# A change to a kernel

A Trainium2 kernel in raw Bass. Each change is traced through the code before it is run; then its result is given, and at the end why.

## The inputs

From the reference program:

~~~python
kernel_name = 'mk_flamingo_gated_d1_seqx_r4_0a0707'
~~~

The reference program's inputs, by name, type and shape:

~~~text
x: float32 [4, 1024, 256]
ctx_768: float32 [4, 154, 192]
mask_BxS2_bk0: bool [4, 154]
g_xattn: float32 [1]
g_ffn: float32 [1]
L0_xattn_W_q: float32 [256, 512]
L0_xattn_W_k: float32 [192, 512]
L0_xattn_W_v: float32 [192, 512]
L0_xattn_W_o: float32 [512, 256]
L0_xattn_b_o: float32 [256]
L0_ffn_gate_w: float32 [32, 256]
L0_ffn_e_bias: float32 [32]
L0_ffn_up_w: float32 [32, 128, 256]
L0_ffn_down_w: float32 [32, 256, 128]
L0_ffn_shared_up_w: float32 [512, 256]
L0_ffn_shared_down_w: float32 [256, 512]
~~~

## The kernel

This version passes the check below. Parts that the changes do not touch are left out, as marked.

~~~python
from contextlib import ExitStack
import concourse.bass as bass
from concourse import mybir
F32 = mybir.dt.float32
BF16 = mybir.dt.bfloat16
I32 = mybir.dt.int32
U32 = mybir.dt.uint32
U8 = mybir.dt.uint8
ALU = mybir.AluOpType
ACT = mybir.ActivationFunctionType
AX_X = mybir.AxisListType.X
P = 128
EPS = 1e-5
BIG = 3.0e38
RSQRT_MAGIC = 1597463007.0
ROUTED_SCALE = 2.5
N_TOK, D = 4096, 256
NB, J = 4, 154
NH, DH, INNER = 8, 64, 512
KC, MC = D // P, INNER // P
NE, NG, GE, TOPG, TOPK = 32, 8, 4, 4, 6
NT = N_TOK // P
TB = 4
# ... lines 24 to 47 stand in the diff
DONE = [-(-((TOPK * P * t + NE * (P - 1)) // P) // 2) for t in SEG_END[:-1]]
# ... lines 49 to 52 left out
def flamingo_block(nc, x, ctx_t, mask, g_xattn, g_ffn, w_q, w_k, w_v, w_o, b_o, gate_t, e_bias,
# ... lines 54 to 59 left out
    with ExitStack() as ctx:
        def sb(name, shape, dt):
            return ctx.enter_context(nc.sbuf_tensor(name, shape, dt))
        def sem(name):
# ... lines 64 to 73 stand in the diff
        gate_w = sb("gate_w", [P, KC, NE], F32)
        cst = sb("cst", [P, C_ALL], F32)
        ident = cst[:, C_EYE:C_EYE + P]
# ... lines 77 to 87 left out
        ones_bf = sb("ones_bf", [P, P], BF16)
        pad_row = sb("pad_row", [P, ROW], F32)
        st1 = sb("st1", [P, 4, 6], F32)
        mv1 = sb("mv1", [P, NT, 2], F32)
# ... lines 92 to 97 stand in the diff
        x1t = sb("x1t", [P, KC, P], F32)
        x_n2 = sb("x_n2", [P, 8, ROW], F32)
        mid = sb("mid", [P, 12 * ROW + 2 * 1024], F32)
# ... lines 101 to 112 stand in the diff
        h_t = att[:, 1536:2048].rearrange("p (r n) -> p r n", r=2)
        x2t = [a.rearrange("p (c n) -> p c n", c=KC) for a in (
            hid_0[:, 0:1024], hid_0[:, 1024:2048], mid[:, 0:1024], mid[:, 1024:2048], mid[:, 2048:3072],
            mid[:, 12 * ROW:12 * ROW + 1024], mid[:, 12 * ROW + 1024:12 * ROW + 2048], att[:, 2560:3584])]
# ... lines 117 to 123 stand in the diff
        rsum = sb("rsum", [P, 2, NH], F32)
# ... lines 125 to 133 left out
        hot_g = sb("hot_g", [P, TB, TOPG, NG], F32)
# ... lines 135 to 142 stand in the diff
        run_d = sb("run_d", [P, NE], F32)
# ... lines 144 to 165 left out
        exp_i = sb("exp_i", [1, N_TILES], I32)
# ... lines 167 to 175 stand in the diff
        s_wq = sem("query_output_weights_loaded")
        s_const = sem("constants_loaded")
        s_mrow = sem("mask_row_loaded")
        s_sh = sem("shared_weights_loaded")
        s_we = [sem(f"expert_weights_loaded_{i}") for i in range(3)]
# ... lines 181 to 187 stand in the diff
        s_ma = sem("map_saved_by_act")
        s_mv = sem("map_saved_by_dve")
# ... lines 190 to 196 stand in the diff
        s_pn = sem("prob_ready")
        s_ptp = sem("prob_t_psum")
        s_pt = sem("prob_t")
        s_av = sem("attn_out_psum")
        s_x1 = sem("residual_ready")
        s_xn2 = sem("normed_2")
        s_x2p = sem("normed_2_t_psum")
        s_x2t = sem("normed_2_t")
# ... lines 205 to 207 left out
        s_dn = sem("shared_out_psum")
# ... lines 209 to 215 stand in the diff
        s_rk = sem("rank_psum")
        s_rkr = sem("rank_taken")
        s_slot = sem("slots_ready")
        s_sca = [sem(f"rows_scattered_{i}") for i in range(2)]
        s_cnt = sem("counts_psum")
        s_til = sem("tiles_ready")
        s_cum = sem("tiles_cumulated_psum")
        s_pst = sem("tile_compare_ready")
# ... lines 224 to 239 left out
        s_pl2 = [sem(f"late_parts_loaded_{i}") for i in range(N_LAST)]
# ... lines 241 to 273 stand in the diff
        for g, (kind, b, n) in enumerate(groups):
            first_of.setdefault((kind, b), g)
            last_of[kind, b] = g
        def saved(eng, g):
            return (g + 2) // 2 if eng == 0 else (g + 1) // 2
        @block.sync
        def _(sp):
# ... lines 281 to 290 left out
            for i, (a, b, tiles) in enumerate(((0, EARLY_1, 16), (EARLY_1, EARLY_2, 24), (EARLY_2, NE, 32))):
                sp.wait_ge(s_av, tiles)
                sp.dma_start(w_exp[:, a:b, :], w_moe[:, a:b, :]).then_inc(s_we[i], 16)
            sp.wait_ge(s_end, 1)
            regs = [[sp.alloc_register(f"sp_row_{i}_{j}") for j in range(4)] for i in range(4)]
            for q in range(NE // 4):
                sp.load(regs[q % 4], end_i[0:1, 4 * q:4 * q + 4])
                for j in range(4):
                    at = sp.snap(regs[q % 4][j], min_val=0, max_val=DUMMY)
                    sp.dma_start(rows[bass.ds(at, P), :], pad_row[:]).then_inc(s_zf, 16)
            for i in range(2):
                sp.wait_ge(s_sca[i], 16 * 24 * 4)
            sp.wait_ge(s_zf, 16 * (NE + 1))
            sp.wait_ge(s_row, 1)
            sp.wait_ge(s_up, 4 * 5)
            def load_rows(p):
# ... lines 307 to 311 left out
                for j in range(2):
                    at = sp.snap(regs[p // 2 % 4][p % 2 * 2 + j], min_val=0, max_val=DUMMY + NE * P)
# ... lines 314 to 324 left out
            for i in range(N_LAST):
                sp.dma_start(sums[:, i, :, :].rearrange("p k d -> p (k d)"), part_tiles[NT - N_LAST + i]).then_inc(s_pl2[i], 16)
            for t in range(PART_LOAD[100], NT - N_LAST):
                store(t)
            sp.wait_ge(s_st, 16 * NT)
# ... lines 330 to 356 stand in the diff
                b = t // TB
                pool.wait_ge(s_slot, b + 1)
                for k in range(TOPK):
# ... lines 360 to 368 stand in the diff
                pool.wait_ge(s_ey[p % 2], p // 2 + 1)
# ... lines 370 to 374 left out
        def _(act):
            A = nc.scalar
            act.dma_start(gates[:, 0:1], g_xattn.partition_broadcast(P)).then_inc(s_const, 16)
            act.dma_start(gates[:, 1:2], g_ffn.partition_broadcast(P)).then_inc(s_const, 16)
            act.dma_start(cst[:], consts).then_inc(s_const, 16)
# ... lines 380 to 421 stand in the diff
                    act.wait_ge(s_av, T)
                n = 256 if g == 2 else 512
                A.activation(prob_t[:, 512 * g:512 * g + n], ps[:, 3 + g % 2, 0:n], ACT.Copy).then_inc(s_pt, 1)
# ... lines 425 to 431 stand in the diff
                A.activation(h, h, ACT.Square).then_inc(s_h, 1)
# ... lines 433 to 442 left out
            def save_x2t(b, j):
                act.wait_ge(s_x2p, 2 * b + j + 1)
                if b == NBLK - 1:
                    act.wait_ge(s_av, NT)
                A.activation(x2t[b][:, :, 256 * j:256 * j + 256].rearrange("p c (t n) -> p c t n", t=2),
                             ps[:, 5 - j, :].rearrange("p (t c n) -> p c t n", t=2, c=KC), ACT.Copy).then_inc(s_x2t, 1)
            def logits_exp(b):
                act.wait_ge(s_lg, b + 1)
# ... lines 451 to 472 stand in the diff
# ... lines 473 to 491 left out
            def save_out(p):
# ... lines 493 to 496 left out
                for j in range(2):
                    ins = A.activation(y_sb[:, p % 4, j * D:(j + 1) * D], ps[:, 6, j * D:(j + 1) * D], ACT.Copy,
                                       scale=pair_w[:, p // 2 % 4, j, 0:1])
                ins.then_inc(s_ey[0], 1)
            def load_parts(t):
                if t in (0, *SEG_END):
                    done = DONE[(0, *SEG_END).index(t)]
# ... lines 504 to 524 left out
            for t in range(NT - N_LAST, NT):
                act.wait_ge(s_fin, t + 1)
                act.dma_start(out_tiles[t], x_all[:, t, :]).then_inc(s_st, 16)
# ... lines 528 to 537 stand in the diff
# ... lines 538 to 549 left out
# ... lines 550 to 597 stand in the diff
                V.tensor_reduce(nmax[:, T % 2, h:h + n], ps[:, q, 0:n * J].rearrange("p (a j) -> p a j", a=n),
                                op=ALU.max, axis=AX_X, negate=True).then_inc(s_max, 1)
            def invert(T):
                dve.wait_ge(s_exp, 3 * T + 3)
                V.reciprocal(rsum[:, T % 2, :], esum[:, T % 2, :]).then_inc(s_rs, 1)
            def residual(T):
                dve.wait_ge(s_av, T + 1)
                V.tensor_tensor(x_all[:, T, :], ps[:, 7, 0:D], x_all[:, T, :], ALU.add).then_inc(s_x1, 1)
                dve.drain()
                V.bn_stats(st2[:], x_all[:, T, :])
                dve.drain()
                V.bn_aggr(mv2[:, T % (2 * TB), :], st2[:])
            def norm_out(b):
# ... lines 611 to 619 stand in the diff
                                    ALU.subtract, ALU.mult).then_inc(s_xn2, 1)
            def add_shared(i, h):
                dve.wait_ge(s_dn, 2 * i + h + 1)
# ... lines 623 to 629 left out
            def router_groups(b):
# ... lines 631 to 700 left out
            def rank_taken(b):
                dve.wait_ge(s_rk, b + 1)
                V.tensor_tensor(slot_e[:], ps[:, 5, 0:P].rearrange("p (t e) -> p t e", t=TB),
                                base_e.unsqueeze(1).broadcast_to([P, TB, NE]), ALU.add).then_inc(s_rkr, 1)
            def router_slots(b):
                V.tensor_reduce(run_d[:], sel[:].rearrange("p t e -> p e t"), op=ALU.add, axis=AX_X)
                dve.drain()
                V.tensor_tensor(live, live, run_d[:], ALU.add)
                V.tensor_tensor(picked[:], hot[:], slot_e[:].unsqueeze(2).broadcast_to([P, TB, TOPK, NE]), ALU.mult)
                dve.drain()
                if TB * (b + 1) in SEG_END[:-1]:
                    seg = SEG_END.index(TB * (b + 1)) + 1
                    V.tensor_copy(run[:, seg * NE:(seg + 1) * NE], live)
# ... lines 714 to 726 stand in the diff
                    norm_in(T + 2)
# ... lines 728 to 746 stand in the diff
            router_slots(6)
# ... lines 748 to 844 left out
            for t in range(NT - N_LAST, NT):
# ... lines 846 to 852 left out
                V.tensor_tensor(x_all[:, t, :], ps[:, t % 4, 0:D], x_all[:, t, :], ALU.add).then_inc(s_fin, 1)
        @block.tensor
        def _(pe):
# ... lines 856 to 888 stand in the diff
                    for c in (2 * n, 2 * n + 1):
                        pairs = [m for m, ch in AV if ch == c]
                        for m in pairs:
                            at = P + c * P - 2 * m * J
# ... lines 893 to 936 stand in the diff
                    if c % 4 == 0:
                        pe.wait_ge(s_pt, 3 * T + c // 4 + 1)
                    ins = M(ps[:, 7, 0:D], prob_t[:, c * P:(c + 1) * P], maps_u[b][:, c, :], start=c == 0, stop=c == NCH - 1)
                ins.then_inc(s_av, 1)
            def normed_2_t(b, j):
                pe.wait_ge(s_xn2, TB * b + 2 * j + 2)
                if j == 1:
                    pe.wait_ge(s_pt, 3 * min(TB * b + 6, NT))
                elif b >= 1:
                    pe.wait_ge(s_rkr, b)
                for i in range(2):
                    T = TB * b + 2 * j + i
                    for c in range(KC):
                        ins = nc.tensor.transpose(ps[:, 5 - j, i * 256 + c * P:i * 256 + (c + 1) * P],
                                                  normed(T)[:, c * P:(c + 1) * P], ident)
                ins.then_inc(s_x2p, 1)
            def logits(b):
                pe.wait_ge(s_x2t, 2 * b + 2)
                for i in range(TB):
                    for c in range(KC):
                        ins = M(ps[:, 5, i * NE:(i + 1) * NE], x2t[b][:, c, i * P:(i + 1) * P], gate_w[:, c, :],
                                start=c == 0, stop=c == KC - 1, skip_group_check=True)
                ins.then_inc(s_lg, 1)
            def ranks(b):
                pe.wait_ge(s_sel, b + 1)
                if b >= 1:
                    pe.wait_ge(s_slot, b)
                o = ps[:, 5, 0:P].rearrange("p (t e) -> p t e", t=TB)
                M(o, tri_bf[:], sel[:], start=True, stop=False, skip_group_check=True)
                M(o, ones_bf[:], live.unsqueeze(1).broadcast_to([P, TB, NE]), start=False, stop=False, skip_group_check=True)
                for i in range(TB - 1):
                    ins = M(o[:, i + 1:TB, :], ones_bf[:], sel[:, i:i + 1, :].broadcast_to([P, TB - 1 - i, NE]),
                            start=False, stop=i == TB - 2, skip_group_check=True)
                ins.then_inc(s_rk, 1)
# ... lines 971 to 980 stand in the diff
                    ins = M(ps[:, s, :], up_sh[:, c, s, :], x2t[i][:, c, :], start=c == 0, stop=c == KC - 1)
                ins.then_inc(s_up, 1)
            def down(i):
# ... lines 984 to 990 stand in the diff
# ... lines 991 to 993 left out
                    ins.then_inc(s_dn, 1)
# ... lines 995 to 1001 left out
            def down_late(t):
                if t % TB == 0:
                    pe.wait_ge(s_h, t + TB)
                if t > TB * GAP:
                    pe.wait_ge(s_acc2, t - TB * GAP)
                for s in range(4):
# ... lines 1008 to 1032 stand in the diff
            normed_2_t(7, 1)
# ... lines 1034 to 1053 left out
            M(ps[:, 5, 256:256 + N_TILES], exp_m[:], inside, start=True, stop=True, skip_group_check=True).then_inc(s_tab, 1)
            for s in range(4):
                up(4, s)
            down(3)
# ... lines 1058 to 1064 stand in the diff
            regs = [[pe.alloc_register(f"pe_exp_{i}_{j}") for j in range(4)] for i in range(2)]
# ... lines 1066 to 1133 left out
def kernel(x, ctx_768, mask_BxS2_bk0, g_xattn, g_ffn, L0_xattn_W_q, L0_xattn_W_k, L0_xattn_W_v, L0_xattn_W_o,
# ... lines 1135 to 1140 left out
    shape = x.shape
    f32 = np.float32
    def by_rows(a, chunks):
        a = np.asarray(a, f32)
# ... lines 1145 to 1150 stand in the diff
    sup = np.asarray(L0_ffn_shared_up_w).reshape(4, P, KC, P).transpose(3, 2, 0, 1).reshape(P, -1)
# ... lines 1152 to 1163 left out
    arrays = {
        "x": x.reshape(-1, D),
# ... lines 1166 to 1172 stand in the diff
        "w_sh": np.concatenate([sup, sdn], axis=1),
# ... lines 1174 to 1186 left out
~~~

## The check

Each version is built for the chip and then run in the instruction-level simulator with its race detector on. The run must end, and the outputs must be finite and agree with the reference within bounds. A version can fail by a data race, a semaphore race, a deadlock, NaN or inf, wrong values, a read of memory that it has not written, or a refusal by the build. The simulator fills memory that was never written with NaN and refuses most reads of bytes that still belong to an earlier tile.

## Change 1, to the kernel above

~~~diff
--- before.py
+++ after.py
@@ -24,24 +24,28 @@
 NBLK = NT // TB
 HJ = NH * J
 NCH = -(-HJ // P)
-BANK_H = (3, 3, 2)
-BANK_0 = (0, 3, 6)
-MAP_HEADS = ([(0, 0), (2, 0), (4, 0)], [(1, 0), (3, 0), (5, 0)], [(6, 0), (6, 1)], [(7, 0), (7, 1)],
-             [(0, 1), (2, 1), (4, 1)], [(1, 1), (3, 1), (5, 1)])
+BANK_H = (3, 2, 3)
+BANK_0 = (0, 3, 5)
+HALVES = ((0, 5), (1, 6), (2, 4), (3, 7))
 REGION = N_TOK + P
 N_TILES = 224
 N_PAIRS = N_TILES // 2
 DUMMY = NE * REGION
 WIN = P + 2 * J + P
-MAP_A, MAP_U = KC * HJ, NCH * D
-MAP = MAP_A + MAP_U
-EARLY_1 = 19
+U_SIZE, K_SIZE = NCH * D, MC * NB * J
+K_AT = NB * U_SIZE
+Q_AT = K_AT + K_SIZE
+PROB_AT = Q_AT + MC * P
+TAIL = NE * 512
+RING_BANKS = (0, 1, 2, 3, 4, 5, 7)
+FIRST_Q = 31
+EARLY_1 = 10
 AV = [(m, c) for m in range(MC) for c in range(NCH) if c * P < (2 * m + 2) * J and (c + 1) * P > 2 * m * J]
 C_EYE, C_IOTA, C_BASE, C_TRI, C_CUM, C_TILE, C_EXP, C_SEG, C_PAD, C_DST = 0, 128, 160, 192, 320, 448, 672, 673, 674, 675
 C_ALL = C_DST + TB * TOPK
 R_ID, R_W, R_TO, R_BASE, ROW = D, D + TOPK, D + 2 * TOPK, D + 3 * TOPK, D + 3 * TOPK + 2
-EARLY_2 = 29
-GAP = 6
+EARLY_2 = 15
+GAP = 7
 NSEG = 4
 ROW_0 = DUMMY - TOPK * N_TOK
 SEG_END = (12, 20, 28, NT)
@@ -64,10 +68,11 @@
             return ctx.enter_context(nc.semaphore(name))
         ps = ctx.enter_context(nc.psum_tensor("ps", [P, 8, 512], F32))
         x_all = sb("x_all", [P, NT, D], F32)
-        big = sb("big", [P, NB * MAP], F32)
-        maps_a = [big[:, b * MAP:b * MAP + MAP_A].rearrange("p (c n) -> p c n", c=KC) for b in range(NB)]
-        maps_u = [big[:, b * MAP + MAP_A:(b + 1) * MAP].rearrange("p (c n) -> p c n", c=NCH) for b in range(NB)]
-        w_exp = big[:, 0:NE * 512].rearrange("p (e n) -> p e n", e=NE)
+        big = sb("big", [P, TAIL + 4 * TB * P + TB * ROW + 560], F32)
+        maps_u = [big[:, b * U_SIZE:(b + 1) * U_SIZE].rearrange("p (c n) -> p c n", c=NCH) for b in range(NB)]
+        k_all = big[:, K_AT:Q_AT].rearrange("p (m n) -> p m n", m=MC)
+        q_t = big[:, Q_AT:PROB_AT].rearrange("p (m n) -> p m n", m=MC)
+        w_exp = big[:, 0:TAIL].rearrange("p (e n) -> p e n", e=NE)
         w_shared = sb("w_shared", [P, 2048], F32)
         up_sh = w_shared[:, 0:1024].rearrange("p (c s n) -> p c s n", c=KC, s=4)
         down_sh = w_shared[:, 1024:2048].rearrange("p (s n) -> p s n", s=4)
@@ -92,6 +97,7 @@
         rstd1 = sb("rstd1", [P, NT], F32)
         nwt = sb("nwt", [P, 3, NT], F32)
         st2 = sb("st2", [P, 6], F32)
+        mask_bf = sb("mask_bf", [P, NB, J], BF16)
         mv2 = sb("mv2", [P, 2 * TB, 2], F32)
         rstd2 = sb("rstd2", [P, TB], F32)
         x_n1 = sb("x_n1", [P, 2, D], F32)
@@ -101,12 +107,12 @@
         ring = mid[:, 0:12 * ROW].rearrange("p (r j d) -> p r j d", r=6, j=2)
         hid = sb("hid", [P, 2, 4, TB * P], F32)
         h_late = hid[:, 1, :, :]
-        h_odd = big[:, NE * 512:NE * 512 + 4 * TB * P].rearrange("p (s n) -> p s n", s=4)
-        h_shared = [h_late, h_odd] * 3 + [h_late] * 2
-        x_n2b = big[:, NE * 512 + 4 * TB * P:NE * 512 + 4 * TB * P + TB * ROW].rearrange("p (t d) -> p t d", t=TB)
+        h_odd = big[:, TAIL:TAIL + 4 * TB * P].rearrange("p (s n) -> p s n", s=4)
+        h_shared = [h_late, h_odd] * 3 + [h_late, h_late]
+        x_n2b = big[:, TAIL + 4 * TB * P:TAIL + 4 * TB * P + TB * ROW].rearrange("p (t d) -> p t d", t=TB)
         hid_0 = hid[:, 0, :, :].rearrange("p s n -> p (s n)")
         att = sb("att", [P, 3 * NCH * P], F32)
-        prob = att[:, 0:2 * NCH * P].rearrange("p (r n) -> p r n", r=2)
+        prob = [att[:, 0:NCH * P], att[:, NCH * P:2 * NCH * P], big[:, PROB_AT:PROB_AT + NCH * P]]
         prob_t = att[:, 2 * NCH * P:3 * NCH * P]
         xt = att[:, 0:1024].rearrange("p (r n) -> p r n", r=2)
         h_tok = att[:, 1024:1536].rearrange("p (r n) -> p r n", r=2)
@@ -117,7 +123,7 @@
         y_sb = hid[:, 0, :, :]
         sums = big[:, 0:N_LAST * TOPK * D].rearrange("p (r k d) -> p r k d", r=N_LAST, k=TOPK)
         parts_sb = [a.rearrange("p (k d) -> p k d", k=TOPK) for a in (
-            big[:, NE * 512:NE * 512 + TOPK * D], big[:, NE * 512 + TOPK * D:NE * 512 + 2 * TOPK * D],
+            big[:, TAIL:TAIL + TOPK * D], big[:, TAIL + TOPK * D:TAIL + 2 * TOPK * D],
             x_n2[:, :, :].rearrange("p t d -> p (t d)")[:, 0:TOPK * D])]
         nmax = sb("nmax", [P, 2, NH], F32)
         esum = sb("esum", [P, 2, NH], F32)
@@ -135,8 +141,7 @@
         masked = sb("masked", [P, TB, NE], F32)
         hot = sb("hot", [P, TB, TOPK, NE], F32)
         picked = sb("picked", [P, TB, TOPK, NE], F32)
-        mask_f = hot[0:1, :, :, :].rearrange("p t k e -> p (t k e)")[:, 0:NB * J].rearrange("p (b j) -> p b j", b=NB)
-        mask_u8 = picked[0:1, :, :, :].rearrange("p t k e -> p (t k e)")[:, 0:NB * J // 4].bitcast(U8).rearrange("p (b j) -> p b j", b=NB)
+        mask_u8 = picked[:, :, :, :].rearrange("p t k e -> p (t k e)")[:, 0:NB * J // 4].bitcast(U8)
         sel = sb("sel", [P, TB, NE], BF16)
         run = sb("run", [P, (NSEG + 1) * NE], BF16)
         live = run[:, NSEG * NE:(NSEG + 1) * NE]
@@ -167,9 +172,8 @@
         end_i = sb("end_i", [1, NE], I32)
         flat = hid[:, :, :, :].rearrange("p a s n -> p (a s n)")
         wk, wv, wq, wo = [flat[:, i * 1024:(i + 1) * 1024].rearrange("p (c n) -> p c n", c=n)
-                          for i, n in enumerate((2, 2, MC, MC))]
+                          for i, n in enumerate((2, 2, KC, MC))]
         ctx_s = prob_t[:, 0:2 * NB * J].rearrange("p (c n) -> p c n", c=2)
-        k_pad = prob[:, :, 0:HJ].rearrange("p b (h j) -> p b h j", h=NH)
         v_pad = mid[:, 0:2 * MC * WIN].rearrange("p (b m w) -> p b m w", b=2, m=MC)
         s_x = [sem(f"x_loaded_{i}") for i in range(4)]
         s_wk = sem("key_value_weights_loaded")
@@ -181,7 +185,6 @@
         s_clr = sem("buffers_cleared")
         s_ready = sem("constants_ready")
         s_tanh = sem("tanh_ready")
-        s_wqc = sem("query_weights_centred")
         s_mask = sem("mask_row_ready")
         s_mfix = sem("maps_completed")
         s_mp = sem("map_psum")
@@ -190,7 +193,10 @@
         s_xn1 = sem("normed_1")
         s_x1p = sem("normed_1_t_psum")
         s_x1t = sem("normed_1_t")
+        s_qp = sem("queries_psum")
+        s_q = sem("queries")
         s_sc = sem("scores_psum")
+        s_half = sem("bank_1_writes_of_row_half")
         s_max = sem("max_ready")
         s_exp = sem("exp_ready")
         s_rs = sem("sum_inverted")
@@ -209,7 +215,6 @@
         s_acc = sem("shared_added")
         s_dn2 = sem("late_shared_out_psum")
         s_acc2 = sem("late_shared_added")
-        s_spare = sem("spare_rows_cleared")
         s_lg = sem("logits_psum")
         s_le = sem("logits_exp")
         s_sel = sem("selection_ready")
@@ -241,33 +246,20 @@
         s_pp = sem("parts_psum")
         s_fin = sem("tile_finished")
         s_st = sem("output_stored")
+        norm_sets = [x_n2[:, 0:TB, :], x_n2[:, TB:2 * TB, :], x_n2b]
         def normed(t):
-            return x_n2[:, t % 8, :] if t < NT - TB else x_n2b[:, t % TB, :]
+            return norm_sets[t // TB % 3][:, t % TB, :]
         def normed_blk(b):
-            return x_n2[:, TB * (b % 2):TB * (b % 2) + TB, :] if b < NBLK - 1 else x_n2b
+            return norm_sets[b % 3]
         block = ctx.enter_context(nc.Block())
         def map_groups():
-            for b in range(NB):
-                if b == 0:
+            for b in range(0, NB, 2):
+                for kind in "kv":
                     for m in range(MC):
-                        yield "k", 0, m
-                    for m in range(MC):
-                        yield "v", 0, m
-                for n in range(6):
-                    yield "a", b, n
-                if b == 1:
-                    for m in range(MC):
-                        yield "k", 1, m
-                for n in range(5):
-                    yield "u", b, n
-                if b == 1:
-                    for m in range(MC):
-                        yield "v", 1, m
-        def map_dst(b, n):
-            maps = maps_a[b].rearrange("p c (h j) -> p c h j", h=NH)
-            if n in (2, 3):
-                return maps[:, :, 6 + n % 2, :]
-            return maps[:, n // 4, n % 2:6:2, :]
+                        yield kind, b // 2, m
+                for i in range(2):
+                    for n in range(5):
+                        yield "u", b + i, n
         groups = list(map_groups())
         first_of = {}
         last_of = {}
@@ -330,27 +322,23 @@
         @block.gpsimd
         def _(pool):
             nc.gpsimd.memset(v_pad[:, :, :, :], 0.0)
-            nc.gpsimd.memset(prob[:, :, :], 0.0)
+            for r in range(3):
+                nc.gpsimd.memset(prob[r][:, HJ:NCH * P], 0.0)
             nc.gpsimd.memset(pad_row[:], 0.0)
-            nc.gpsimd.memset(x_n2[:, :, R_BASE:ROW], 0.0)
+            for r in range(3):
+                nc.gpsimd.memset(norm_sets[r][:, :, R_BASE:ROW], 0.0)
             nc.gpsimd.memset(skip_m[:], 0.0)
             nc.gpsimd.memset(run[:], 0.0)
-            nc.gpsimd.memset(x_n1[:, :, 0:1], 1.0)
             nc.gpsimd.memset(ones_bf[:], 1.0).then_inc(s_clr, 1)
-            pool.wait_ge(s_mask, 1)
             pool.wait_ge(s_ready, 1)
             for b in range(NB):
-                pool.wait_ge(s_ma, saved(0, last_of["a", b]))
-                pool.wait_ge(s_mv, saved(1, last_of["a", b]))
-                nc.gpsimd.tensor_copy(maps_a[b][0:1, 0, :].rearrange("p (h j) -> p h j", h=NH),
-                                      mask_f[:, b:b + 1, :].broadcast_to([1, NH, J]))
                 pool.wait_ge((s_ma, s_mv)[first_of["u", b] % 2], saved(first_of["u", b] % 2, first_of["u", b]))
                 nc.gpsimd.tensor_tensor(maps_u[b][:, 0, :], maps_u[b][:, 0, :], bias_o[:], ALU.add)
                 nc.gpsimd.tensor_tensor(maps_u[b][0:J - P, 1, :], maps_u[b][0:J - P, 1, :], bias_o[0:J - P, :],
                                         ALU.add).then_inc(s_mfix, 1)
             def normalise(T):
                 pool.wait_ge(s_rs, T + 1)
-                p3 = prob[:, T % 2, 0:HJ].rearrange("p (h j) -> p h j", h=NH)
+                p3 = prob[T % 3][:, 0:HJ].rearrange("p (h j) -> p h j", h=NH)
                 nc.gpsimd.tensor_tensor(p3, p3, rsum[:, T % 2, :].unsqueeze(2).broadcast_to([P, NH, J]),
                                         ALU.mult).then_inc(s_pn, 1)
             def scatter(t):
@@ -360,9 +348,9 @@
                     nc.gpsimd.indirect_dma_start(
                         rows, bass.IndirectOffsetOnAxis(ap=slots[:, t, k:k + 1], axis=0), normed(t), None
                     ).then_inc(s_sca[b % 2], 16)
-            for T in range(NT + 10):
-                if T >= 10:
-                    scatter(T - 10)
+            for T in range(NT + 11):
+                if T >= 11:
+                    scatter(T - 11)
                 if T < NT:
                     normalise(T)
             for p in range(N_PAIRS):
@@ -380,42 +368,48 @@
             act.dma_start(bias_o[:], b_o.partition_broadcast(P)).then_inc(s_const, 16)
             act.dma_start(bias_e[:], e_bias.partition_broadcast(P)).then_inc(s_const, 16)
             act.dma_start(gate_w[:], gate_t).then_inc(s_const, 16)
-            act.dma_start(mask_u8, mask.rearrange("(a b) j -> a b j", a=1)).then_inc(s_mrow, 16)
+            act.dma_start(mask_u8, mask.rearrange("b j -> (b j)").partition_broadcast(P)).then_inc(s_mrow, 16)
             act.wait_ge(s_const, 16 * 6)
             A.activation(tanh_g[:], gates[:], ACT.Tanh).then_inc(s_tanh, 1)
             act.drain()
+            def save_x1t(T):
+                act.wait_ge(s_x1p, T + 1)
+                A.activation(x1t[:, :, :].rearrange("p c n -> p (c n)"), ps[:, 6, 0:256], ACT.Copy).then_inc(s_x1t, 1)
+            def save_q(T):
+                act.wait_ge(s_qp, T + 1)
+                A.activation(q_t[:, :, :].rearrange("p m n -> p (m n)"), ps[:, 6, :], ACT.Copy).then_inc(s_q, 1)
             for g, (kind, b, n) in enumerate(groups):
                 if g % 2:
                     continue
-                bank = g % 8
+                bank = RING_BANKS[g % 7]
                 act.wait_ge(s_mp, g + 1)
-                if kind == "a":
-                    src = ps[:, bank, 0:len(MAP_HEADS[n]) * J].rearrange("p (h j) -> p h j", j=J)
-                    A.activation(map_dst(b, n), src, ACT.Copy, scale=DH ** -0.5).then_inc(s_ma, 1)
+                if g == FIRST_Q + 1:
+                    save_x1t(0)
+                if g == FIRST_Q + 3:
+                    save_q(0)
+                if kind == "k":
+                    A.activation(k_all[:, n, 2 * b * J:2 * (b + 1) * J], ps[:, bank, 0:2 * J], ACT.Copy,
+                                 scale=DH ** -0.5).then_inc(s_ma, 1)
                 elif kind == "u":
                     A.activation(maps_u[b][:, 2 * n:2 * n + 2, :].rearrange("p c n -> p (c n)"), ps[:, bank, :],
                                  ACT.Copy, scale=tanh_g[:, 0:1]).then_inc(s_ma, 1)
                 else:
                     if b == 1:
-                        act.wait_ge(s_mp, last_of["a" if kind == "k" else "u", 1] + 1)
+                        act.wait_ge(s_mp, last_of["u", 1] + 1)
                     for i in range(2):
                         r = slice(i * DH, (i + 1) * DH)
                         src = ps[r, bank, 0:2 * J].rearrange("p (b j) -> p b j", b=2)
-                        dst = k_pad[r, :, 2 * n + i, :] if kind == "k" else v_pad[r, :, n, P + i * J:P + (i + 1) * J]
-                        ins = A.activation(dst, src, ACT.Copy)
+                        ins = A.activation(v_pad[r, :, n, P + i * J:P + (i + 1) * J], src, ACT.Copy)
                     ins.then_inc(s_ma, 1)
             def exps(T, q):
                 act.wait_ge(s_max, 3 * T + q + 1)
-                if q == 0 and T >= 2:
-                    act.wait_ge(s_ptp, 3 * T - 3)
+                if q == 0 and T >= 3:
+                    act.wait_ge(s_ptp, 3 * T - 6)
                 for i in range(BANK_H[q]):
                     h = BANK_0[q] + i
-                    ins = A.activation(prob[:, T % 2, h * J:(h + 1) * J], ps[:, q, i * J:(i + 1) * J], ACT.Exp,
+                    ins = A.activation(prob[T % 3][:, h * J:(h + 1) * J], ps[:, q, i * J:(i + 1) * J], ACT.Exp,
                                        bias=nmax[:, T % 2, h:h + 1], accum_out=esum[:, T % 2, h:h + 1])
                 ins.then_inc(s_exp, 1)
-            def save_x1t(T):
-                act.wait_ge(s_x1p, T + 1)
-                A.activation(x1t[:, :, :].rearrange("p c n -> p (c n)"), ps[:, 6, 0:256], ACT.Copy).then_inc(s_x1t, 1)
             def save_prob_t(T, g):
                 act.wait_ge(s_ptp, 3 * T + g + 1)
                 if g == 0 and T >= 1:
@@ -425,7 +419,7 @@
             def hidden(i, s):
                 act.wait_ge(s_up, 4 * i + s + 1)
                 if s == 0 and i >= 2:
-                    act.wait_ge(s_dn, 2 * (i if i == GAP else i - 1))
+                    act.wait_ge(s_dn, 2 * (i - 1))
                 h = h_shared[i][:, s, :]
                 A.activation(h, ps[:, s, :], ACT.Relu).then_inc(s_relu, 1)
                 act.drain()
@@ -451,22 +445,27 @@
                 if b >= 1:
                     act.wait_ge(s_sel, b)
                 A.activation(exp_l[:, :, :].rearrange("p t e -> p (t e)"), ps[:, 5, 0:P], ACT.Exp, scale=-1.0).then_inc(s_le, 1)
-            save_x1t(0)
-            for T in range(NT + 1):
-                if T % 4 == 3 and T >= 7:
-                    logits_exp((T - 7) // 4)
+            for T in range(NT + 2):
                 if T + 1 < NT:
                     save_x1t(T + 1)
-                if T >= 1:
-                    save_prob_t(T - 1, 0)
-                    save_prob_t(T - 1, 1)
-                    save_prob_t(T - 1, 2)
+                if T >= 2:
+                    save_prob_t(T - 2, 0)
                 if T < NT:
-                    for q in range(3):
-                        exps(T, q)
-                if T % 4 == 2 and T >= 6:
-                    save_x2t((T - 6) // 4, 0)
-                    save_x2t((T - 6) // 4, 1)
+                    exps(T, 0)
+                if T >= 2:
+                    save_prob_t(T - 2, 1)
+                    save_prob_t(T - 2, 2)
+                if T < NT:
+                    exps(T, 1)
+                if T % 4 == 0 and T >= 8:
+                    logits_exp((T - 8) // 4)
+                if T + 1 < NT:
+                    save_q(T + 1)
+                if T < NT:
+                    exps(T, 2)
+                if T % 4 == 3 and T >= 7:
+                    save_x2t((T - 7) // 4, 0)
+                    save_x2t((T - 7) // 4, 1)
             for s in range(4):
                 hidden(0, s)
             save_x2t(7, 0)
@@ -528,10 +527,6 @@
         @block.vector
         def _(dve):
             V = nc.vector
-            dve.wait_ge(s_wq, 32)
-            V.tensor_tensor(wq[:, :, 1:D], wq[:, :, 1:D], wq[:, :, 0:1].broadcast_to([P, MC, D - 1]), ALU.subtract)
-            dve.drain()
-            V.memset(wq[:, :, 0:1], 0.0).then_inc(s_wqc, 1)
             def newton(var, y, a, half, tmp):
                 V.tensor_scalar(a, var, EPS, None, ALU.add)
                 V.tensor_scalar(half, var, EPS, -0.5, ALU.add, ALU.mult)
@@ -550,48 +545,55 @@
             dve.wait_ge(s_const, 16 * 6)
             dve.wait_ge(s_tanh, 1)
             dve.wait_ge(s_mrow, 16)
-            V.tensor_scalar(mask_f, mask_u8, -1.0, BIG, ALU.add, ALU.mult).then_inc(s_mask, 1)
+            V.tensor_scalar(mask_bf[:].rearrange("p b j -> p (b j)"), mask_u8, -1.0, BIG / DH, ALU.add, ALU.mult).then_inc(s_mask, 1)
             V.tensor_copy(tri_bf[:], cst[:, C_TRI:C_TRI + P])
             V.tensor_scalar(bias_o[:], bias_o[:], tanh_g[:, 0:1], None, ALU.mult)
             dve.wait_ge(s_clr, 1)
             V.memset(pad_row[:, R_BASE:R_BASE + 1], 1.0)
             V.tensor_copy(exp_m[:], exp_p.broadcast_to([P, P])).then_inc(s_ready, 1)
-            done = 0
+            def stats(t):
+                dve.wait_ge(s_x[t // 8], 16)
+                for i in range(2):
+                    V.bn_stats(st1[:, t % 4 + i, :], x_all[:, t + i, :])
+                dve.drain()
+                for i in range(2):
+                    V.bn_aggr(mv1[:, t + i, :], st1[:, t % 4 + i, :])
+            def norm_in_scale(t):
+                dve.drain()
+                n = slice(t, t + NT // 2)
+                newton(mv1[:, n, 1], rstd1[:, n], nwt[:, 0, n], nwt[:, 1, n], nwt[:, 2, n])
+            def norm_in(T):
+                if T >= 2:
+                    dve.wait_ge(s_x1p, T - 1)
+                V.tensor_scalar(x_n1[:, T % 2, :], x_all[:, T, :], mv1[:, T, 0:1], rstd1[:, T:T + 1],
+                                ALU.subtract, ALU.mult).then_inc(s_xn1, 1)
             for g, (kind, b, n) in enumerate(groups):
                 if g % 2 == 0:
                     continue
-                bank = g % 8
+                bank = RING_BANKS[g % 7]
                 dve.wait_ge(s_mp, g + 1)
-                if kind == "a":
-                    src = ps[:, bank, 0:len(MAP_HEADS[n]) * J].rearrange("p (h j) -> p h j", j=J)
-                    V.tensor_scalar(map_dst(b, n), src, DH ** -0.5, None, ALU.mult).then_inc(s_mv, 1)
+                if kind == "k":
+                    V.tensor_scalar(k_all[:, n, 2 * b * J:2 * (b + 1) * J], ps[:, bank, 0:2 * J], DH ** -0.5, None,
+                                    ALU.mult).then_inc(s_mv, 1)
                 elif kind == "u":
                     V.tensor_scalar(maps_u[b][:, 2 * n:2 * n + 2, :].rearrange("p c n -> p (c n)"), ps[:, bank, :],
                                     tanh_g[:, 0:1], None, ALU.mult).then_inc(s_mv, 1)
                 else:
                     if b == 1:
-                        dve.wait_ge(s_mp, last_of["a" if kind == "k" else "u", 1] + 1)
+                        dve.wait_ge(s_mp, last_of["u", 1] + 1)
                     for i in range(2):
                         r = slice(i * DH, (i + 1) * DH)
                         src = ps[r, bank, 0:2 * J].rearrange("p (b j) -> p b j", b=2)
-                        dst = k_pad[r, :, 2 * n + i, :] if kind == "k" else v_pad[r, :, n, P + i * J:P + (i + 1) * J]
-                        ins = V.tensor_copy(dst, src)
+                        ins = V.tensor_copy(v_pad[r, :, n, P + i * J:P + (i + 1) * J], src)
                     ins.then_inc(s_mv, 1)
-                if g >= 17 and done < NT:
-                    dve.wait_ge(s_x[done // 8], 16)
-                    for i in range(2):
-                        V.bn_stats(st1[:, done % 4 + i, :], x_all[:, done + i, :])
-                    dve.drain()
-                    for i in range(2):
-                        V.bn_aggr(mv1[:, done + i, :], st1[:, done % 4 + i, :])
-                    done += 2
-            dve.drain()
-            newton(mv1[:, :, 1], rstd1[:], nwt[:, 0, :], nwt[:, 1, :], nwt[:, 2, :])
-            def norm_in(T):
-                if T >= 2:
-                    dve.wait_ge(s_x1p, T - 1)
-                V.tensor_scalar(x_n1[:, T % 2, 1:D], x_all[:, T, 1:D], mv1[:, T, 0:1], rstd1[:, T:T + 1],
-                                ALU.subtract, ALU.mult).then_inc(s_xn1, 1)
+                if g >= 7:
+                    stats(g - 7)
+                if g == 21:
+                    norm_in_scale(0)
+                    norm_in(0)
+                    norm_in(1)
+            stats(NT - 2)
+            norm_in_scale(NT // 2)
             def maxima(T, q):
                 dve.wait_ge(s_sc, 3 * T + q + 1)
                 h, n = BANK_0[q], BANK_H[q]
@@ -611,9 +613,9 @@
                 dve.drain()
                 mv = mv2[:, b % 2 * TB:(b % 2 + 1) * TB, :]
                 newton(mv[:, :, 1], rstd2[:], nwt[:, 0, 0:TB], nwt[:, 1, 0:TB], nwt[:, 2, 0:TB])
-                if 2 <= b < NBLK - 1:
-                    dve.wait_ge(s_x2p, 2 * (b - 1))
-                    dve.wait_ge(s_sca[b % 2], 16 * 24 * (b // 2))
+                if b >= 3:
+                    dve.wait_ge(s_x2p, 2 * (b - 2))
+                    dve.wait_ge(s_sca[(b - 3) % 2], 16 * 24 * ((b - 3) // 2 + 1))
                 for i in range(TB):
                     T = TB * b + i
                     V.tensor_scalar(normed(T)[:, 0:D], x_all[:, T, :], mv[:, i, 0:1], rstd2[:, i:i + 1],
@@ -714,13 +716,11 @@
                 V.tensor_reduce(slot_f[:], picked[:], op=ALU.add, axis=AX_X)
                 dve.drain()
                 V.tensor_copy(slots[:, TB * b:TB * b + TB, :], slot_f[:]).then_inc(s_slot, 1)
-            norm_in(0)
-            norm_in(1)
-            for T in range(NT + 1):
-                if T >= 2:
-                    residual(T - 2)
-                if T % 4 == 1 and T >= 9:
-                    rank_taken((T - 9) // 4)
+            for T in range(NT + 2):
+                if T >= 3:
+                    residual(T - 3)
+                if T % 4 == 2 and T >= 10:
+                    rank_taken((T - 10) // 4)
                 if T < NT:
                     maxima(T, 0)
                 if T + 2 < NT:
@@ -728,19 +728,18 @@
                 if T < NT:
                     maxima(T, 1)
                     maxima(T, 2)
+                if T % 4 == 2 and T >= 10:
+                    router_weights((T - 10) // 4)
+                    router_slots((T - 10) // 4)
+                if T % 4 == 3 and T >= 7:
+                    norm_out((T - 7) // 4)
+                if T % 4 == 0 and T >= 8:
+                    router_groups((T - 8) // 4)
                 if T % 4 == 1 and T >= 9:
-                    router_weights((T - 9) // 4)
-                    router_slots((T - 9) // 4)
-                if T % 4 == 2 and T >= 6:
-                    norm_out((T - 6) // 4)
-                if T % 4 == 3 and T >= 7:
-                    router_groups((T - 7) // 4)
-                if T % 4 == 0 and T >= 8:
-                    router_select((T - 8) // 4)
+                    router_select((T - 9) // 4)
                 if T < NT:
                     invert(T)
             residual(NT - 1)
-            V.memset(x_n2b[:, :, R_BASE:ROW], 0.0).then_inc(s_spare, 1)
             rank_taken(6)
             norm_out(7)
             router_weights(6)
@@ -856,33 +855,34 @@
             M = nc.tensor.matmul
             pe.wait_ge(s_clr, 1)
             pe.wait_ge(s_wk, 16 * 3)
+            def normed_1_t(T):
+                pe.wait_ge(s_xn1, T + 1)
+                if T == 0:
+                    pe.wait_ge(s_ready, 1)
+                else:
+                    pe.wait_ge(s_q, T)
+                for c in range(KC):
+                    ins = nc.tensor.transpose(ps[:, 6, c * P:(c + 1) * P], x_n1[:, T % 2, c * P:(c + 1) * P], ident)
+                ins.then_inc(s_x1p, 1)
+            def queries(T):
+                pe.wait_ge(s_x1t, T + 1)
+                for m in range(MC):
+                    for c in range(KC):
+                        ins = M(ps[:, 6, m * P:(m + 1) * P], wq[:, c, m * P:(m + 1) * P], x1t[:, c, :],
+                                start=c == 0, stop=c == KC - 1, skip_group_check=True)
+                ins.then_inc(s_qp, 1)
             for g, (kind, b, n) in enumerate(groups):
-                bank = g % 8
-                if g >= 8:
-                    pe.wait_ge((s_ma, s_mv)[g % 2], saved(g % 2, g - 8))
+                bank = RING_BANKS[g % 7]
+                if g >= 7:
+                    pe.wait_ge((s_ma, s_mv)[(g - 7) % 2], saved((g - 7) % 2, g - 7))
                 if kind in "kv":
                     w = wk if kind == "k" else wv
                     for c in range(2):
                         ins = M(ps[:, bank, 0:2 * J], w[:, c, n * P:(n + 1) * P], ctx_s[:, c, 2 * b * J:2 * (b + 1) * J],
                                 start=c == 0, stop=c == 1)
-                elif kind == "a":
-                    if n == 0:
-                        pe.wait_ge(s_wqc, 1)
-                        pe.wait_ge(s_ma, saved(0, last_of["k", b // 2]))
-                        pe.wait_ge(s_mv, saved(1, last_of["k", b // 2]))
-                    if n % 2:
-                        continue
-                    if g >= 7:
-                        pe.wait_ge((s_ma, s_mv)[(g + 1) % 2], saved((g + 1) % 2, g - 7))
-                    for i in range(len(MAP_HEADS[n])):
-                        for half in range(2):
-                            h, c = MAP_HEADS[n + half][i]
-                            r = slice(half * DH, (half + 1) * DH)
-                            ins = M(ps[:, (bank + half) % 8, i * J:(i + 1) * J], wq[r, h // 2, c * P:(c + 1) * P],
-                                    k_pad[r, b % 2, h, :], start=True, stop=True, skip_group_check=True)
-                            if half == 0 and i == len(MAP_HEADS[n]) - 1:
-                                ins.then_inc(s_mp, 1)
                 else:
+                    if g == first_of["u", 0]:
+                        pe.wait_ge(s_wq, 32)
                     if n == 0:
                         pe.wait_ge(s_ma, saved(0, last_of["v", b // 2]))
                         pe.wait_ge(s_mv, saved(1, last_of["v", b // 2]))
@@ -893,44 +893,66 @@
                             ins = M(ps[:, bank, c % 2 * D:(c % 2 + 1) * D], v_pad[:, b % 2, m, at:at + P], wo[:, m, :],
                                     start=m == pairs[0], stop=m == pairs[-1], skip_group_check=True)
                 ins.then_inc(s_mp, 1)
+                if g == FIRST_Q:
+                    normed_1_t(0)
+                if g == FIRST_Q + 2:
+                    queries(0)
+            normed_1_t(1)
             pe.wait_ge(s_ma, saved(0, len(groups) - 1))
             pe.wait_ge(s_mv, saved(1, len(groups) - 1))
-            pe.wait_ge(s_ready, 1)
-            def normed_1_t(T):
-                pe.wait_ge(s_xn1, T + 1)
+            pe.wait_ge(s_mask, 1)
+            def bank_free(T, q):
                 if T >= 1:
-                    pe.wait_ge(s_x1t, T)
-                for c in range(KC):
-                    ins = nc.tensor.transpose(ps[:, 6, c * P:(c + 1) * P], x_n1[:, T % 2, c * P:(c + 1) * P], ident)
-                ins.then_inc(s_x1p, 1)
-            def scores(T):
+                    pe.wait_ge(s_exp, 3 * T - 2 + q)
+            def mask_row(b, q):
+                r = slice(DH, 2 * DH) if q == 2 else slice(0, DH)
+                return M(ps[:, q, 0:BANK_H[q] * J].rearrange("p (h j) -> p h j", j=J), ones_bf[r, :],
+                         mask_bf[r, b:b + 1, :].broadcast_to([DH, BANK_H[q], J]), start=True, stop=False,
+                         skip_group_check=True)
+            def head(b, m, half):
+                h = HALVES[m][half]
+                q = 0 if h < BANK_0[1] else 1 if h < BANK_0[2] else 2
+                r = slice(half * DH, (half + 1) * DH)
+                at = (h - BANK_0[q]) * J
+                return M(ps[:, q, at:at + J], q_t[r, m, :], k_all[r, m, b * J:(b + 1) * J], start=False, stop=True,
+                         skip_group_check=True)
+            def scores_0(T):
                 b = T // (NT // NB)
-                pe.wait_ge(s_x1t, T + 1)
-                if T % (NT // NB) == 0:
-                    pe.wait_ge(s_mfix, b + 1)
-                for q, nh in enumerate(BANK_H):
-                    if T >= 1:
-                        pe.wait_ge(s_exp, 3 * T - 2 + q)
-                    n = slice(BANK_0[q] * J, (BANK_0[q] + nh) * J)
-                    for c in range(KC):
-                        ins = M(ps[:, q, 0:nh * J], x1t[:, c, :], maps_a[b][:, c, n], start=c == 0, stop=c == KC - 1,
-                                skip_group_check=True)
-                    ins.then_inc(s_sc, 1)
-                    if q == 1 and T % 4 == 3 and T >= 7:
-                        logits((T - 7) // 4)
+                pe.wait_ge(s_q, T + 1)
+                bank_free(T, 0)
+                mask_row(b, 0)
+                bank_free(T, 2)
+                mask_row(b, 2)
+                mask_row(b, 1).then_inc(s_half, 1)
+                for m in range(2):
+                    head(b, m, 0)
+                    head(b, m, 1)
+                pe.wait_ge(s_half, 2 * T + 1)
+                head(b, 2, 0).then_inc(s_sc, 1)
+                head(b, 2, 1).then_inc(s_half, 1)
+            def scores_1(T):
+                b = T // (NT // NB)
+                pe.wait_ge(s_half, 2 * T + 2)
+                head(b, 3, 0).then_inc(s_sc, 1)
+                head(b, 3, 1).then_inc(s_sc, 1)
             def probs_t(T, g):
                 if g == 0:
                     pe.wait_ge(s_pn, T + 1)
                     if T >= 1:
                         pe.wait_ge(s_pt, 3 * T)
-                elif g == 2:
+                elif g == 1:
+                    if T >= 7:
+                        pe.wait_ge(s_x2t, 2 * ((T - 3) // TB))
+                else:
                     pe.wait_ge(s_pt, 3 * T + 1)
                 for c in range(4 * g, min(4 * g + 4, NCH)):
                     ins = nc.tensor.transpose(ps[:, (3, 4, 3)[g], c % 4 * P:(c % 4 + 1) * P],
-                                              prob[:, T % 2, c * P:(c + 1) * P], ident)
+                                              prob[T % 3][:, c * P:(c + 1) * P], ident)
                 ins.then_inc(s_ptp, 1)
             def attn_out(T):
                 b = T // (NT // NB)
+                if T % (NT // NB) == 0:
+                    pe.wait_ge(s_mfix, b + 1)
                 if T >= 1:
                     pe.wait_ge(s_x1, T)
                 for c in range(NCH):
@@ -971,10 +993,11 @@
             def up(i, s):
                 if i == 0 and s == 0:
                     pe.wait_ge(s_sh, 16)
-                    pe.wait_ge(s_x2t, 2 * GAP)
                     pe.wait_ge(s_exp, 3 * NT)
                 if i == 0 and s == 3:
                     pe.wait_ge(s_pt, 3 * NT)
+                if s == 0:
+                    pe.wait_ge(s_x2t, 2 * i + 2)
                 if i >= 1:
                     pe.wait_ge(s_relu, 4 * i + s - 3)
                 for c in range(KC):
@@ -984,7 +1007,7 @@
                 pe.wait_ge(s_h, 4 * i + 4)
                 for h in range(2):
                     if i == 0:
-                        pe.wait_ge((s_x1t, s_x1)[h], NT)
+                        pe.wait_ge((s_q, s_x1)[h], NT)
                     else:
                         pe.wait_ge(s_acc, 2 * i - 1 + h)
                     for t in (2 * h, 2 * h + 1):
@@ -1008,25 +1031,32 @@
                     ins = M(ps[:, 5, t % 2 * D:(t % 2 + 1) * D], h_late[:, s, t % TB * P:(t % TB + 1) * P], down_sh[:, s, :],
                             start=s == 0, stop=s == 3, skip_group_check=True)
                 ins.then_inc(s_dn2, 1)
-            normed_1_t(0)
-            for T in range(NT + 1):
+            for T in range(NT + 2):
                 if T < NT:
-                    scores(T)
-                else:
+                    scores_0(T)
+                elif T == NT + 1:
                     for s in range(3):
                         up(0, s)
+                if T >= 2:
+                    probs_t(T - 2, 0)
+                if T < NT:
+                    scores_1(T)
                 if T + 1 < NT:
-                    normed_1_t(T + 1)
-                if T >= 1:
-                    probs_t(T - 1, 0)
-                    probs_t(T - 1, 1)
-                    probs_t(T - 1, 2)
-                    attn_out(T - 1)
-                if T % 4 == 2 and T >= 6:
-                    normed_2_t((T - 6) // 4, 0)
-                    normed_2_t((T - 6) // 4, 1)
+                    queries(T + 1)
+                if T >= 2:
+                    probs_t(T - 2, 1)
+                    probs_t(T - 2, 2)
                 if T % 4 == 0 and T >= 8:
-                    ranks((T - 8) // 4)
+                    logits((T - 8) // 4)
+                if T >= 2:
+                    attn_out(T - 2)
+                if T + 2 < NT:
+                    normed_1_t(T + 2)
+                if T % 4 == 3 and T >= 7:
+                    normed_2_t((T - 7) // 4, 0)
+                    normed_2_t((T - 7) // 4, 1)
+                if T % 4 == 1 and T >= 9:
+                    ranks((T - 9) // 4)
             up(0, 3)
             normed_2_t(7, 0)
             up(1, 0)
@@ -1058,7 +1088,10 @@
             for s in range(4):
                 up(5, s)
             down(4)
+            for s in range(4):
+                up(6, s)
             down(5)
+            down(6)
             pe.wait_ge(s_row, 1)
             for i in range(3):
                 pe.wait_ge(s_we[i], 16)
@@ -1145,6 +1178,9 @@
         full = np.zeros((chunks * P, a.shape[1]), f32)
         full[:a.shape[0]] = a
         return full.reshape(chunks, P, -1).transpose(1, 0, 2)
+    def by_halves(a):
+        a = np.asarray(a, f32)
+        return a.reshape(a.shape[0], NH, DH)[:, [h for pair in HALVES for h in pair], :].reshape(a.shape[0], -1)
     up, down = np.asarray(L0_ffn_up_w), np.asarray(L0_ffn_down_w)
     ups = up.transpose(2, 0, 1).reshape(KC, P, NE, P).transpose(1, 2, 0, 3).reshape(P, NE, 2 * P)
     downs = down.transpose(2, 0, 1)
@@ -1166,7 +1202,7 @@
         "ctx_t": by_rows(np.asarray(ctx_768).transpose(2, 0, 1).reshape(-1, NB * J), 2),
         "mask": np.asarray(mask_BxS2_bk0),
         "g_xattn": np.asarray(g_xattn), "g_ffn": np.asarray(g_ffn),
-        "w_q": by_rows(np.asarray(L0_xattn_W_q).T, MC), "w_k": by_rows(L0_xattn_W_k, 2),
+        "w_q": by_rows(by_halves(L0_xattn_W_q), KC), "w_k": by_rows(by_halves(L0_xattn_W_k), 2),
         "w_v": by_rows(L0_xattn_W_v, 2), "w_o": by_rows(L0_xattn_W_o, MC),
         "b_o": np.asarray(L0_xattn_b_o), "gate_t": by_rows(np.asarray(L0_ffn_gate_w).T, KC),
         "e_bias": np.asarray(L0_ffn_e_bias),
~~~

### Trace

1. The diff in order.
 - Constants: banks 0/1/2 hold 3/2/3 heads, HALVES pairs heads, RING_BANKS has seven banks, EARLY_1/2 = 10/15, GAP = 7.
 - `big` gets a new layout: maps_u, k_all, q_t, a third prob.
 - New mask_bf, and a mask DMA broadcast to all partitions.
 - wq is viewed with KC chunks; k_pad and mask_f are gone.
 - s_wqc and s_spare are removed; s_qp, s_q and s_half are added.
 - norm_sets has three members; map_groups drops "a".
 - Pool: memsets, scatter lag 11.
 - ACT: save_q, new loop order.
 - DVE: stats, norm_in_scale, new norm_out waits, lag 3.
 - PE: queries, mask_row, head, scores split, new probs_t wait, new loop.
 - up/down 6 move; host permutes W_q and W_k by heads.

2. Space in `big`. HJ = 1232, NCH = 10, U_SIZE = 2560, K_AT = 10240, K_SIZE = 2464, Q_AT = 12704, PROB_AT = 13216, prob end 14496, below TAIL = 16384. The size is 16384+2048+1104+560 = 20096, equal to the old 4·(2464+2560).

3. Do early expert loads overwrite live maps? Experts 0..9 fill 0..5119, exactly maps_u[0] and [1], after s_av 16. Experts 10..14 fill 5120..7679, maps_u[2], after 24. The rest cover maps_u[3], k_all, q_t and prob[2] after 32. Each b serves 8 tiles, so this holds.

4. Map ring. There are 36 groups. PE at g waits for saved(g-7) on the engine of parity (g-7)%2, which copied that bank. Bank 6 is outside the ring. Group 31 is followed by normed_1_t(0), ACT saves it at g = 32, queries(0) follows g = 33, and save_q(0) is at g = 34. No cycle appears. stats covers 0..14 by g = 21, so norm_in_scale(0) over 0..15 has its inputs; stats(30) completes the other half.

5. Scores. Half 0 holds heads 0,1,2,3 and half 1 holds 5,6,4,7. Bank 0 takes only row half 0, bank 2 only half 1. Bank 1 takes the mask (half 0), head 4 (half 1) and head 3 (half 0). The Trainium skill's PSUM page says that different row tiles must not write one bank together. `pe.wait_ge(s_half, 2 * T + 1)` stands before head 4 and `2 * T + 2` before head 3, so bank 1 is serial. bank_free(T, 2) waits 3T exps, which also frees bank 1. The mask sums 64 bf16 copies of BIG/64, about 3.0e38, finite.

6. q_t and x1t reuse. save_q(T+1) waits s_qp T+2, issued after scores_1(T). save_x1t(T+1) waits s_x1p T+2, whose transposes waited s_q T+1. Both close.

7. Norm sets. norm_out(b) rewrites the set of b-3. `dve.wait_ge(s_x2p, 2 * (b - 2))` covers its transposes. Next: `dve.wait_ge(s_sca[(b - 3) % 2], 16 * 24 * ((b - 3) // 2 + 1))`. Can other increments meet that value? Scatters of block k increment s_sca[k%2], so blocks b-3 and b-1 share one semaphore.
 For b = 3 the wait is s_sca[0] ≥ 384. Block 0 supplies 24 DMAs of 16, and block 2 also increments s_sca[0]. DVE runs router_slots(2) at T = 18 (s_slot 3) and invert(18) in the same iteration; norm_out(3) comes at T = 19. Pool runs scatter(8) at its T = 19, needing s_slot 3 and, through normalise(18), s_rs 19. Both exist before norm_out(3). Nothing makes Pool wait for block 0's scatters to finish before issuing block 2's.
 So 384 can be reached with block 2 increments while some block 0 scatter is outstanding. The Trainium skill's DMA page says that completion is not ordered between DMAs and warns of two in flight sharing one semaphore. In the former code norm_out(b) waited for b-2, parity b, while b-1 used the other semaphore; that separation is lost. b = 4 to 7 repeat it.

8. Bank 4. normed_2_t(b, 1) writes it at PE T = 4b+7, and save_x2t(b, 1) reads it at the end of ACT T = 4b+7. The next writer is probs_t(4b+6, 1) at PE T = 4b+8. Its wait is `2 * ((T - 3) // TB)` with argument 4b+6, giving 2b, not 2b+2. For b = 0 there is no wait at all. Does something else order it? queries(4b+9) stands before it and waits s_x1t 4b+10, made by ACT at the start of T = 4b+8, after save_x2t(b). ACT is FIFO, so the middle trips close.
 For b = 6 the loop is T = 32: queries needs T+1 < 32 and is absent, scores are absent. probs_t(30, 0) waits s_pn 31 and s_pt 90, both available before save_x2t(6, 1). probs_t(30, 1) waits s_x2t 12 only, while the read of bank 4 brings 14. This access is unordered too, a data race late in the run.

9. Remaining places. prob[T%3] reuse: exps(T,0) waits s_ptp 3T-6, all transposes of T-3. The last up/down: up(6) uses x2t of block 6 and hidden(6) writes h_late; hidden(6) waits s_dn 10. down(6)'s consumer stands in lines left out. x_n2b's R_BASE columns are cleared at the start, outside the maps, and s_clr orders that.

10. Two faults stand. The shared s_sca wait is met first, at norm_out(3), near T = 19, and holds for every later block. The bank 4 overlap comes only at T = 32. The forecast is a semaphore race on s_sca, with the bank 4 data race as the alternative if the checker treats the Pool DMAs as ordered.

Verdict before the run: it fails with a semaphore race (chance of passing: 10 in 100).

### Result

The version failed with a semaphore race.

~~~text
SemaphoreRace: DVE (I-6548) waits for semaphore $151 rows_scattered_0 >= 384, which can be met by Pool (I-2261) (incremented it to 16), Pool (I-2264) (incremented it to 32), Pool (I-2267) (incremented it to 48), Pool (I-2270) (incremented it to 64), Pool (I-2273) (incremented it to 80), Pool (I-2276) (incremented it to 96), Pool (I-2282) (incremented it to 112), Pool (I-2285) (incremented it to 128), Pool (I-2288) (incremented it to 144), Pool (I-2291) (incremented it to 160), Pool (I-2294) (incremented it to 176), Pool (I-2297) (incremented it to 192), Pool (I-2303) (incremented it to 208), Pool (I-2306) (incremented it to 224), Pool (I-2309) (incremented it to 240), Pool (I-2312) (incremented it to 256), Pool (I-2315) (incremented it to 272), Pool (I-2318) (incremented it to 288), Pool (I-2324) (incremented it to 304), Pool (I-2327) (incremented it to 320), Pool (I-2330) (incremented i
~~~

## Trying a fix

Step 7 found it: norm_out(3)'s DVE wait on rows_scattered_0 >= 384 (16 * 24) counts Pool increments from blocks 0 and 2; the printed list is cut. Three norm sets need three semaphores. Step 8's bank 4 slip, (T - 3) instead of (T - 2) in probs_t, is mended too.

~~~diff
--- before.py
+++ after.py
@@ -222,5 +222,5 @@
         s_rkr = sem("rank_taken")
         s_slot = sem("slots_ready")
-        s_sca = [sem(f"rows_scattered_{i}") for i in range(2)]
+        s_sca = [sem(f"rows_scattered_{i}") for i in range(3)]
         s_cnt = sem("counts_psum")
         s_til = sem("tiles_ready")
@@ -291,6 +291,6 @@
                     at = sp.snap(regs[q % 4][j], min_val=0, max_val=DUMMY)
                     sp.dma_start(rows[bass.ds(at, P), :], pad_row[:]).then_inc(s_zf, 16)
-            for i in range(2):
-                sp.wait_ge(s_sca[i], 16 * 24 * 4)
+            for i in range(3):
+                sp.wait_ge(s_sca[i], 16 * 24 * len(range(i, NBLK, 3)))
             sp.wait_ge(s_zf, 16 * (NE + 1))
             sp.wait_ge(s_row, 1)
@@ -348,5 +348,5 @@
                     nc.gpsimd.indirect_dma_start(
                         rows, bass.IndirectOffsetOnAxis(ap=slots[:, t, k:k + 1], axis=0), normed(t), None
-                    ).then_inc(s_sca[b % 2], 16)
+                    ).then_inc(s_sca[b % 3], 16)
             for T in range(NT + 11):
                 if T >= 11:
@@ -616,5 +616,5 @@
                 if b >= 3:
                     dve.wait_ge(s_x2p, 2 * (b - 2))
-                    dve.wait_ge(s_sca[(b - 3) % 2], 16 * 24 * ((b - 3) // 2 + 1))
+                    dve.wait_ge(s_sca[b % 3], 16 * 24 * (b // 3))
                 for i in range(TB):
                     T = TB * b + i
@@ -942,6 +942,6 @@
                         pe.wait_ge(s_pt, 3 * T)
                 elif g == 1:
-                    if T >= 7:
-                        pe.wait_ge(s_x2t, 2 * ((T - 3) // TB))
+                    if T >= 6:
+                        pe.wait_ge(s_x2t, 2 * ((T - 2) // TB))
                 else:
                     pe.wait_ge(s_pt, 3 * T + 1)
~~~

At norm_out(b), semaphore b % 3 has increments only from blocks b - 3 and earlier of that residue; block b scatters after the wait. SP's final counts become 1152, 1152 and 768, which sum to the 192 scatters. probs_t(30, 1) now waits for s_x2t 14, given by ACT at T = 31, so no cycle appears. One more semaphore is used. The remaining risk is the moved block 6 work, whose ACT and DVE parts are largely left out. Chance of passing: 77 in 100.

The patched version passed the check.

The pass confirms that no semaphore race is left under the check; the patched version was not run on a chip. The three-semaphore patch cures the fault and keeps the three row sets, at the price of one more semaphore. "Three norm sets need three semaphores" is too strong: making Pool wait for block b-3 before it scatters block b-1 would also order them. The `probs_t` hunk was not tested alone and is unproven by the runs.

## Why change 1 failed

The deciding rule is the checker's: an increment that a wait did not count is harmless if it is ordered after the wait or after the increments that were counted. Block 2's first six, from `scatter(8)`, are ordered after neither. The Trainium skill's DMA page gives the reason: two DMAs in flight that share one semaphore can fill each other's count. Before the change, the next block on the awaited semaphore was block b itself, whose slots are computed after `norm_out(b)`.

A chip could be harmed as well: rows may be overwritten while an old scatter still reads them (not run).

The trace in hindsight. Step 7 decided it: it named the semaphore, the value and the wait, and the message names the same three. The printed list is cut within block 0's 24 increments, so block 2's part rests on the code, and the passing patch, which moves block 2 to another semaphore, bears it out.

False in step 7: "b = 4 to 7 repeat it". Only b = 4, 5 and 6 do. At b = 7 the old wait is 1152, the sum of blocks 0, 2 and 4, and block 6's scatters need `router_slots(6)`, which follows `norm_out(7)`. Step 10 repeats this with "holds for every later block".

Step 8's second fault survives recounting: `probs_t(30, 1)` waits for 12 where 14 is needed. No run showed it, since the first message came before and the patched version waits for 2·((30 − 2)//4) = 14. Step 9 left `down(6)`'s consumer to unprinted lines; the patched version passes with them as they are.

To carry over. When a buffer rotation goes from two sets to three, recount each completion semaphore indexed by parity. A wait that counts block b-3 and not block b-1 may share its semaphore with block b-1 only if block b-1's increments are ordered after that wait or after the increments of block b-3 that it counts; otherwise block b-1's DMAs may already be in flight and fill the count.
